# A change to a kernel

A Trainium2 kernel in raw Bass. Each change is traced through the code before it is run; then its result is given, and at the end why.

## The inputs

From the reference program:

~~~python
kernel_name = 'mk_gnn_ffn_d4_gnn_r16_f70b1a'
~~~

The reference program's inputs, by name, type and shape:

~~~text
x: float32 [3125, 256]
src: int32 [103125]
dst: int32 [103125]
edge_attr_64: float32 [103125, 64]
edge_type_8: int32 [103125]
edge_weight: float32 [103125]
node_type_4: int32 [3125]
L0_gnn_w: float32 [256, 256]
L0_gnn_b: float32 [256]
L0_ffn_sW1: float32 [256, 256]
L0_ffn_sb1: float32 [256]
L0_ffn_sW2: float32 [256, 128]
L0_ffn_sb2: float32 [128]
L0_ffn_sW3: float32 [128, 256]
L0_ffn_sb3: float32 [256]
L0_ffn_eW1: float32 [4, 256, 128]
L0_ffn_eb1: float32 [4, 128]
L0_ffn_eW2: float32 [4, 128, 64]
L0_ffn_eb2: float32 [4, 64]
L0_ffn_eW3: float32 [4, 64, 256]
L0_ffn_eb3: float32 [4, 256]
L0_ffn_gW: float32 [256, 4]
L0_ffn_gb: float32 [4]
L1_gnn_k_linears: float32 [4, 256, 256]
L1_gnn_q_linears: float32 [4, 256, 256]
L1_gnn_v_linears: float32 [4, 256, 256]
L1_gnn_a_linears: float32 [4, 256, 256]
L1_gnn_relation_att: float32 [8, 4, 64, 64]
L1_gnn_relation_msg: float32 [8, 4, 64, 64]
L1_gnn_relation_pri: float32 [8, 4]
L1_gnn_skip: float32 [4]
L1_ffn_gamma: float32 [256]
L1_ffn_beta: float32 [256]
L1_ffn_Wr: float32 [256, 8]
L1_ffn_br: float32 [8]
L1_ffn_W1: float32 [8, 256, 512]
L1_ffn_b1: float32 [8, 512]
L1_ffn_W2: float32 [8, 512, 256]
L1_ffn_b2: float32 [8, 256]
L2_gnn_Wq: float32 [256, 256]
L2_gnn_Wk: float32 [256, 256]
L2_gnn_Wv: float32 [256, 256]
L2_gnn_W1: float32 [64, 256]
L2_gnn_b1: float32 [256]
L2_gnn_W2: float32 [256, 8]
L2_gnn_b2: float32 [8]
L2_gnn_Wo: float32 [256, 256]
L2_gnn_bo: float32 [256]
L2_ffn_Wr: float32 [256, 8]
L2_ffn_br: float32 [8]
L2_ffn_ln_g: float32 [8, 256]
L2_ffn_ln_b: float32 [8, 256]
L2_ffn_W1: float32 [8, 256, 1024]
L2_ffn_b1: float32 [8, 1024]
L2_ffn_W2: float32 [8, 1024, 256]
L2_ffn_b2: float32 [8, 256]
L3_gnn_W: float32 [256, 256]
L3_gnn_a_src: float32 [256]
L3_gnn_a_dst: float32 [256]
L3_gnn_bias: float32 [256]
L3_ffn_Wr: float32 [256, 8]
L3_ffn_br: float32 [8]
L3_ffn_W1: float32 [8, 256, 256]
L3_ffn_b1: float32 [8, 256]
L3_ffn_g1: float32 [8, 256]
L3_ffn_be1: float32 [8, 256]
L3_ffn_m1: float32 [8, 256]
L3_ffn_v1: float32 [8, 256]
L3_ffn_W2: float32 [8, 256, 256]
L3_ffn_b2: float32 [8, 256]
L3_ffn_g2: float32 [8, 256]
L3_ffn_be2: float32 [8, 256]
L3_ffn_m2: float32 [8, 256]
L3_ffn_v2: float32 [8, 256]
L3_ffn_Wo: float32 [8, 256, 256]
L3_ffn_bo: float32 [8, 256]
~~~

## The kernel

This version passes the check below. Parts that the changes do not touch are left out, as marked.

~~~python
from contextlib import ExitStack
import numpy as np
import concourse.bass as bass
from concourse import mybir
F32 = mybir.dt.float32
BF16 = mybir.dt.bfloat16
I32 = mybir.dt.int32
ACT = mybir.ActivationFunctionType
ALU = mybir.AluOpType
AX = mybir.AxisListType
P = 128
NODES, EDGES, D = 3125, 103125, 256
KK = D // P
# ... lines 14 to 28 left out
RUN = 2
SLOT_BATCH, SLOT_UNIT = 16, 8
SLOTS = 864
SLOT_BATCHES = SLOTS // SLOT_BATCH
# ... lines 33 to 80 left out
def setup(k):
# ... lines 82 to 84 left out
    k.ident_b = nc.alloc_sbuf_tensor("ident_b", [P, P], BF16)
# ... lines 86 to 94 left out
    k.slot_tile = nc.alloc_sbuf_tensor("slot_tile", [1, SLOTS // RUN], I32)
# ... lines 96 to 153 left out
def align_edges(k):
# ... lines 155 to 160 left out
    tile_dram = nc.dram_tensor("slot_tiles", [1, places // RUN], I32, kind="Internal").ap()
    flag_dram = nc.dram_tensor("chunk_flags", [2, places], F32, kind="Internal").ap()
    with k.phase() as ph:
# ... lines 164 to 170 left out
        tile_i = ph.sb("tile_i", [P, Q // RUN], I32)
# ... lines 172 to 186 left out
        with nc.Block() as block:
# ... lines 188 to 199 left out
            def _(dve):
                step = Chain(dve, chained)
                dve.wait_ge(consts, 3)
                dve.tensor_copy(k.ident_b[:, :], k.ident[:, :])
# ... lines 204 to 212 left out
                step(dve.tensor_scalar(count[:, :], count[:, :], float(RUN * P - 1), None, ALU.add))
# ... lines 214 to 218 left out
                step(dve.scalar_tensor_tensor(shift[:, :], groups[:, :], -float(RUN * P), ends[:, 0:T], ALU.mult, ALU.add))
# ... lines 220 to 235 left out
                step(dve.tensor_copy(tile_i[:, :], tile[:, ::RUN]))
# ... lines 237 to 262 left out
                B = SLOT_BATCH
# ... lines 264 to 288 left out
            def _(sp):
# ... lines 290 to 293 left out
                sp.dma_start(k.slot_tile[0:1, :], tile_dram[:, 0:SLOTS // RUN]).then_inc(loaded, 16)
# ... lines 295 to 316 left out
QUAD = 32
# ... lines 318 to 327 left out
class EdgeMLP:
    def __init__(self, k, ph):
        self.k = k
        F = 64
        self.w1, self.w2 = ph.sb("edge_w1", [2 * F, D]), ph.sb("edge_w2", [P, KK, QUAD])
# ... lines 333 to 343 left out
    def load_weights(self, sp):
# ... lines 345 to 350 left out
        for q in range(JOBS):
            sp.dma_start(self.b2[q * QUAD:q * QUAD + 8, :], a["L2_gnn_b2"]).then_inc(self.w_in, 16)
# ... lines 353 to 359 left out
    def store(self, sp, b, u):
        sp.wait_ge(self.r_out, b + 2)
        for q in range(JOBS):
            edges = bass.ds(b * (JOBS * JOB) + q * JOB, JOB)
            sp.dma_start(self.k.edge_bias[:, edges], self.res[q * QUAD:q * QUAD + 8, u, :]).then_inc(self.stored[u], 16)
# ... lines 365 to 372 left out
    def result(self, pe, b):
        pe.wait_ge(self.h_out, b * (2 * JOBS) + (2 * JOBS + HIDDEN_BANKS))
        pe.wait_ge(self.r_out, b + 1)
        for kk in range(KK):
            for q in range(JOBS):
                ins = pe.matmul(self.r_ps[q * QUAD:(q + 1) * QUAD, 0:JOB], self.w2[:, kk, :], self.hid[:, q, kk, :],
# ... lines 379 to 658 left out
        earlier = ph.sb("earlier", [P, P])
        lane = ph.sb("lane", [P, 1])
        before = ph.sb("before", [P, 2, BATCH])
# ... lines 662 to 865 left out
def gate_weights(k, logits, gates, experts, kind, bias=None, chosen=None):
# ... lines 867 to 870 left out
    with k.phase() as ph:
# ... lines 872 to 878 left out
        with nc.Block() as block:
# ... lines 880 to 894 left out
            def _(dve):
                step = Chain(dve, chained)
                def spread(v):
                    return v[:, :].unsqueeze(2).to_broadcast(shape)
                def exponentials(values, n):
                    step(dve.tensor_reduce(top[:, :], values, AX.X, ALU.max))
                    dve.tensor_tensor(work[:, :, :], values, spread(top), ALU.subtract).then_inc(exp_in, 1)
                    dve.wait_ge(exps, n)
                def divide(out):
                    step(dve.tensor_reduce(total[:, :], work[:, :, :], AX.X, ALU.add))
                    step(dve.reciprocal(total[:, :], total[:, :]))
                    step(dve.tensor_tensor(out, work[:, :, :], spread(total), ALU.mult))
# ... lines 907 to 1098 left out
def assign_slots(k, d, xn, chosen, gates, second_part, out_bias):
    nc = k.nc
    E, NB = d.experts, d.blocks
    with k.phase() as ph:
# ... lines 1103 to 1110 left out
        V, NU, HALVES = 2 * TILES, d.units, 32.0
# ... lines 1112 to 1114 left out
        second, empty, node, unused = (ph.sb(n, [P, NU]) for n in ("second", "empty", "node", "unused"))
# ... lines 1116 to 1120 left out
        with nc.Block() as block:
# ... lines 1122 to 1157 left out
            def _(dve):
# ... lines 1159 to 1212 left out
                step(dve.tensor_scalar(second[:, :], visit_of, HALVES, None, ALU.is_gt))
                step(dve.tensor_scalar(empty[:, :], visit_of, 0.5, None, ALU.is_lt))
                step(dve.scalar_tensor_tensor(node[:, :], second[:, :], -HALVES, visit_of, ALU.mult, ALU.add))
# ... lines 1216 to 1218 left out
                step(dve.scalar_tensor_tensor(node[:, :], second[:, :], float(NPAD), node[:, :], ALU.mult, ALU.add))
                step(dve.tensor_tensor(empty[:, :], empty[:, :], unused[:, :], ALU.mult))
                step(dve.tensor_tensor(d.target[:, :], node[:, :], empty[:, :], ALU.add))
def expert_blocks(k, d, first_part):
    nc = k.nc
    E, C, H, NB = d.experts, d.chunks, d.hidden, d.blocks
# ... lines 1225 to 1337 left out
                    dve.wait_ge(turned, s + 1)
                    if not d.affine:
                        dve.tensor_copy(xT[:, :, :], t_ps[:, :, :]).then_inc(xT_full, 1)
                        return
                    dve.wait_ge(w1_in[u], turn * 16 + 16)
                    for kk in range(KK):
                        at = d.affine_at + 2 * kk
                        ins = dve.tensor_scalar(xT[:, kk, :], t_ps[:, kk, :], w1[:, u, at:at + 1], w1[:, u, at + 1:at + 2],
                                                ALU.mult, ALU.add)
                    ins.then_inc(xT_full, 1)
                def results(s, u, turn, left):
                    if left > 1:
                        keep_rows(s + 2, u, turn + 1)
                    dve.wait_ge(stored[u], turn * 32)
                    e = expert_of(dve, reg, s)
                    for h in range(2):
                        dve.wait_ge(out_full, s * 2 + (h + 5))
                        dve.tensor_tensor(res[:, u, h, :], outs[h][:, 0:D], b2[:, bass.ds(e, 1), :].rearrange("p o d -> p (o d)"),
                                          ALU.add).then_inc(out_out, 1)
                keep_rows(0, 0, 0)
                keep_rows(1, 1, 0)
                dve.wait_ge(w2_in, 16 * (1 + E))
                blocks(dve, results)
def combine_visits(k, d):
    GROUPS = TILES // UNROLL
    with k.phase() as ph:
        got = ph.sb("got", [P, 2, TILES, D])
        got_in = [ph.sem(f"got_in{g}") for g in range(GROUPS)]
        added = ph.sem("added")
        with k.nc.Block() as block:
            def load(eng, n):
                for g in range(GROUPS):
                    rows = d.visits[n * NPAD + g * GROUP:n * NPAD + (g + 1) * GROUP, :]
                    eng.dma_start(got[:, n, g * UNROLL:(g + 1) * UNROLL, :], rows.rearrange("(t p) d -> p t d", p=P)
                                  ).then_inc(got_in[g], 16)
            @block.sync
            def _(sp):
                load(sp, 0)
            @block.scalar
            def _(act):
                load(act, 1)
            @block.vector
            def _(dve):
                for g in range(GROUPS):
                    dve.wait_ge(got_in[g], 16 * 2)
                    for n in range(2):
                        if n == 1:
                            dve.wait_ge(added, (2 * g + 1) * UNROLL)
                        for t in range(g * UNROLL, (g + 1) * UNROLL):
                            xt = k.x[:, t, :]
                            dve.scalar_tensor_tensor(xt, got[:, n, t, :], d.gates[:, n, t:t + 1], xt, ALU.mult, ALU.add
                                                     ).then_inc(added, 1)
def sparse_mixture(k, xn, chosen, gates, experts, hidden, parts, out_bias, affine):
    with k.phase() as ph:
        d = Dispatch(k, ph, experts, hidden, affine)
        assign_slots(k, d, xn, chosen, gates, parts[1], out_bias)
        expert_blocks(k, d, parts[0])
        combine_visits(k, d)
def routed(k, xn, xT, router, experts, logits):
    with k.phase() as ph:
        wr = ph.sb("router", [P, KK, experts])
        def load(sp, sem):
            sp.dma_start(wr[:, :, :], router).then_inc(sem, 16)
            return 16
        def evacuate(dve, t, product, stage, step):
            return dve.tensor_copy(logits[:, bass.ds(t, 1), :], product[:, 0, 0:experts])
        node_tiles(k, ph, xn, experts, load, wr, evacuate, xT=xT)
def load_small(k, pairs):
    with k.phase() as ph:
        loaded = ph.sem("loaded")
        with k.nc.Block() as block:
            @block.sync
            def _(sp):
                for dst, src in pairs:
                    sp.dma_start(dst, src).then_inc(loaded, 16)
                sp.wait_ge(loaded, 16 * len(pairs))
def attention_pass(k, table, qs, heads, sums, bias=None):
    nc = k.nc
    H, B, HD, NB, U = heads, SLOT_BATCH, D // heads, SLOT_BATCHES, SLOT_UNIT
    W, R, E = H * (HD + 1), B * H, U * P
# ... lines 1418 to 1423 stand in the diff
    with k.phase() as ph:
        staged = ph.sb("index_staged", [P, 2, B], I32)
        rows = ph.sb("rows", [P, 4, U, 2 * D])
        rel, spread = ph.sb("rel", [P, 2, E], BF16), ph.sb("spread", [P, 4, U, P], BF16)
        hot = ph.sb("hot", [P, 2, U, P])
        messages = ph.sb("messages", [P, 2, U, H, HD + 1])
        sc, below = ph.sb("sc", [P, 2, B, H]), ph.sb("below_max", [P, B, H])
        same, in_first, in_last = (ph.sb(n, [R, w]) for n, w in (("same", P + 1), ("in_first", P), ("in_last", P)))
        top, joined_in = ph.sb("top", [R, P]), ph.sb("joined_in", [R, 2])
        link, cont = ph.sb("link", [1, 2, H * JOINS]), ph.sb("cont", [1, 2, B])
        ends, merged = ph.sb("ends", [1, 2, H, JOINS]), ph.sb("merged", [1, 2, H, JOINS])
        joins, newest = ph.sb("joins", [1, 2, B, H]), ph.sb("newest", [1, H])
        kept, share = ph.sb("kept", [1, H]), ph.sb("share", [1, H])
        one, less = ph.sb("one", [1, 1]), ph.sb("less", [1, H])
        q_ps = [ph.ps(f"q{n}", [P, RUN, D]) for n in range(QUERY_BANKS)]
        hot_ps = ph.ps("hot_ps", [P, HALF_U, P])
        sum_ps = [ph.ps(f"sum{n}", [P, 512]) for n in range(2)]
# ... lines 1441 to 1446 stand in the diff
        rows_in = [[ph.sem(f"rows_in{n}_{h}") for h in range(2)] for n in range(4)]
        go, spread_full, q_full, q_out, hot_full, hot_out = (
            ph.sem(n) for n in ("go", "spread_full", "q_full", "q_out", "hot_full", "hot_out"))
        reduced, bias_full, scored, s_full, scanned, ends_full, ends_out = (
            ph.sem(n) for n in ("reduced", "bias_full", "scored", "s_full", "scanned", "ends_full", "ends_out"))
        joined, joins_full, joins_out, topped, top_full = (
            ph.sem(n) for n in ("joined", "joins_full", "joins_out", "topped", "top_full"))
        share_in, share_out, change_full, lowered, exp_out = (
            ph.sem(n) for n in ("share_in", "share_out", "change_full", "lowered", "exp_out"))
        weighted, summed, added, rescaled, chained, linked = (
            ph.sem(n) for n in ("weighted", "summed", "added", "rescaled", "chained", "linked"))
        pieced = ph.sem("pieced")
        cleared, turning, loading = ph.sem("cleared"), ph.sem("turning"), ph.sem("loading")
        if bias is not None:
            bias_rows = ph.sb("bias_rows", [R, 2, P])
        LAST = NB // TURN - 1
        def batches(eng, body):
            for u in range(TURN):
                body((0, u), u == 0, NB)
            with eng.Fori(1, LAST) as i:
                for u in range(TURN):
                    body((i, u), False, NB)
            for u in range(TURN):
                body((LAST, u), False, TURN - 1 - u)
        def number(t):
            return t[0] * TURN + t[1]
        def later(t, n):
            return t[0] + (t[1] + n) // TURN, (t[1] + n) % TURN
        def both_turns(t, each):
            return t[0] * each + each
        with nc.Block() as block:
            @block.sync
            def _(sp):
                start = sp.alloc_register(ph._name("first_edge"))
                def load_rel(t, n):
                    b = number(t)
                    sp.wait_ge(spread_full, b * 2 + (n + 1))
                    sp.dma_start(rel[:, n, :], k.slot_rel[:, bass.ds(b * (2 * E) + n * E, E)].to_broadcast([P, E])
                                 ).then_inc(rel_in[n], 16)
                def load_bias(t):
                    b, u = number(t), t[1]
                    sp.wait_ge(bias_full, b + 1)
                    sp.sem_inc(loading, 1)
                    for j in range(B):
                        sp.reg_load(start, k.slot_start[0:1, bass.ds(b * B + j, 1)])
                        at = nc.snap(start, min_val=0, max_val=EDGES)
                        sp.dma_start(bias_rows[j * H:(j + 1) * H, u, :], bias[:, bass.ds(at, P)]).then_inc(bias_in[u], 16)
                def load_pens(t):
                    b = number(t)
                    sp.wait_ge(topped, b + 1)
                    sp.sem_inc(loading, 1)
                    for pen, pens in zip((same, in_first, in_last), k.slot_pens):
                        per_head = pens[:, bass.ds(b * (2 * E), 2 * E)].rearrange("o (j e) -> (o j) e", j=B)
                        sp.dma_start(pen[0:R, 0:P], per_head.unsqueeze(1).to_broadcast([B, H, P])).then_inc(pens_in, 16)
                    by_head = k.batch_links[bass.ds(b, 1), 0:2 * LINK_HEADS * JOINS].rearrange("o (n m) -> o n m", n=2)
                    sp.dma_start(link[0:1, :, :], by_head[:, :, 0:H * JOINS]).then_inc(pens_in, 16)
                    sp.dma_start(cont[0:1, :, :].rearrange("o n i -> o (n i)"),
                                 k.batch_links[bass.ds(b, 1), 2 * LINK_HEADS * JOINS:LINKS]).then_inc(pens_in, 16)
                def load(t, first, left):
                    after, second = later(t, 1), later(t, 2)
                    if left > 1:
                        load_rel(second, 0)
                        load_rel(second, 1)
                    if left:
                        load_pens(after)
                    if left > 1 and bias is not None:
                        load_bias(second)
                load_rel((0, 0), 0)
                load_rel((0, 0), 1)
                if bias is not None:
                    load_bias((0, 0))
                load_pens((0, 0))
                load_rel((0, 1), 0)
                load_rel((0, 1), 1)
                if bias is not None:
                    load_bias((0, 1))
                batches(sp, load)
            @block.gpsimd
            def _(pool):
                def gather(t, first, left):
                    b, u = number(t), t[1]
                    pool.wait_ge(index_staged, b + 1)
                    for g in range(GROUPS):
                        n, h = g // 4, g // 2 % 2
                        if g % 2 == 0:
                            pool.wait_ge(weighted, b * 4 + (n * 2 + h + 1))
                            if n == h == 1:
                                pool.wait_ge(pieced, b * PIECES + PIECES)
                        if not first:
                            if g == 3:
                                pool.wait_ge(s_full, b)
                            if g == 4:
                                pool.wait_ge(ends_full, b)
                            if g == 6:
                                pool.wait_ge(joins_full, b)
                            if g == 7:
                                pool.wait_ge(top_full, b)
                        pool.sem_inc(gathering, 1)
                        for j in range(g % 4 * RUN, (g % 4 + 1) * RUN):
                            pool.indirect_dma_start(
                                out=rows[:, u * 2 + n, j, :], out_offset=None, in_=table,
                                in_offset=bass.IndirectOffsetOnAxis(ap=staged[:, u, n * U + j:n * U + j + 1], axis=0)
                            ).then_inc(rows_in[u * 2 + n][h], 16)
                batches(pool, gather)
            @block.scalar
            def _(act):
                def stage(t):
                    act.activation(staged[:, t[1], :], index[:, bass.ds(number(t) * B, B)], ACT.Copy
                                   ).then_inc(index_staged, 1)
                def keep_hot(t, n, h):
                    b = number(t)
                    act.wait_ge(hot_full, b * 4 + (n * 2 + h + 9))
                    if h == 0:
                        act.wait_ge(summed, b * GROUPS + (n + 1) * (GROUPS // 2))
                    act.activation(hot[:, n, h * HALF_U:(h + 1) * HALF_U, :], hot_ps[:, :, :], ACT.Copy
                                   ).then_inc(hot_out, 1)
                def keep_ends(t):
                    act.wait_ge(ends_full, number(t) + 1)
                    lasts, firsts = (ends_ps[:, n * R:(n + 1) * R].rearrange("o (j h) -> o h j", h=H) for n in range(2))
                    act.activation(ends[0:1, 0, :, 1:], lasts, ACT.Copy).then_inc(ends_out, 1)
                    act.activation(ends[0:1, 1, :, 1:], firsts[:, :, ::-1], ACT.Copy).then_inc(ends_out, 1)
                def exponentials(t, n):
                    act.wait_ge(summed, number(t) * GROUPS + (n + 1) * (GROUPS // 2))
                    act.activation(messages[:, n, :, :, HD], below[:, n * U:(n + 1) * U, :], ACT.Exp).then_inc(exp_out, 1)
                def batch(t, first, left):
                    b, u = number(t), t[1]
                    keep_ends(t)
                    keep_hot(t, 0, 0)
                    keep_hot(t, 0, 1)
                    act.wait_ge(joined, b + 1)
                    act.activation(ends[0:1, 0, :, 0], merged[0:1, 0, :, B], ACT.Copy).then_inc(ends_out, 1)
                    act.wait_ge(joins_full, b + 1)
                    act.activation(joined_in[:, :], joins_ps, ACT.Copy).then_inc(joins_out, 1)
                    act.wait_ge(share_in, b + 1)
                    act.activation(share[0:1, :], kept[0:1, :], ACT.Exp).then_inc(share_out, 1)
                    act.wait_ge(lowered, b + 1)
                    exponentials(t, 0)
                    exponentials(t, 1)
                    if left > 1:
                        for n in range(2):
                            for h in range(2):
                                act.wait_ge(rows_in[u * 2 + n][h], both_turns(t, 16 * HALF_U))
                        act.sem_inc(go, 1)
                        stage(later(t, 2))
                    keep_hot(t, 1, 0)
                    keep_hot(t, 1, 1)
                    act.wait_ge(exp_out, b * 2 + 2)
                    for j in range(HALF_U + OWN, U):
                        for h in range(H):
                            act.activation(messages[:, 1, j, h, 0:HD], rows[:, u * 2 + 1, j, D + h * HD:D + (h + 1) * HD],
                                           ACT.Copy, scale=messages[:, 1, j, h, HD:HD + 1]).then_inc(pieced, 1)
                act.wait_ge(cleared, 5)
                for u in range(2):
                    stage((0, u))
                batches(act, batch)
            @block.tensor
            def _(pe):
                tiles = [pe.alloc_register(ph._name(f"query_tile{n}")) for n in range(2)]
                pe.sem_inc(summed, GROUPS)
                pe.sem_inc(hot_full, 8)
                pe.sem_inc(bias_full, 2)
                pe.wait_ge(cleared, 5)
                def queries(t, g):
                    b, n = number(t), g // (GROUPS // 2)
                    reg = tiles[g % 2]
                    pe.reg_load(reg, k.slot_tile[0:1, bass.ds(b * GROUPS + g, 1)])
                    tile = nc.snap(reg, min_val=0, max_val=TILES - 1)
                    if g % (GROUPS // 2) == 0:
                        pe.wait_ge(spread_full, b * 2 + (n + 3))
                    pe.wait_ge(q_out, b * GROUPS + (g + 1))
                    for r in range(RUN):
                        for m in range(3):
                            ins = pe.matmul(q_ps[g % QUERY_BANKS][:, r, :], spread[:, t[1] * 2 + n, g * RUN % U + r, :],
                                            qs[:, bass.ds(tile, 1), m, :], start=m == 0, stop=m == 2)
                    ins.then_inc(q_full, 1)
                def turn_hot(t, n, h):
                    pe.wait_ge(hot_out, number(t) * 4 + (n * 2 + h + 1))
                    for j in range(HALF_U):
                        ins = pe.matmul(hot_ps[:, j, :], spread[:, t[1] * 2 + n, h * HALF_U + j, :], k.ident_b[:, :],
                                        start=True, stop=True)
                    ins.then_inc(hot_full, 1)
                def add_up(t, g):
                    b, n = number(t), g // (GROUPS // 2)
                    if g * RUN % HALF_U == 0:
                        half = g * RUN // HALF_U
                        pe.wait_ge(hot_out, b * 4 + (half + 2))
                        pe.wait_ge(weighted, b * 4 + (half + 9))
                        if half == 3:
                            pe.wait_ge(pieced, b * PIECES + 3 * PIECES)
                    pe.wait_ge(added, b * GROUPS + (g + 1))
                    for r in range(RUN):
                        j = g * RUN % U + r
                        ins = pe.matmul(sum_ps[g % 2][:, 0:W], hot[:, n, j, :],
                                        messages[:, n, j, :, :].rearrange("p h d -> p (h d)"),
                                        start=r == 0, stop=r == RUN - 1)
                    ins.then_inc(summed, 1)
                def turn_bias(t):
                    b, u = number(t), t[1]
                    pe.wait_ge(rescaled, b)
                    pe.wait_ge(bias_in[u], both_turns(t, 16 * B))
                    pe.sem_inc(turning, 1)
                    pe.transpose(bias_ps, bias_rows[:, u, :], k.ident[0:R, 0:R]).then_inc(bias_full, 1)
                def turn_scores(t):
                    pe.wait_ge(reduced, number(t) * REDUCED + 1)
                    pe.wait_ge(scored, number(t) + 1)
                    pe.sem_inc(turning, 1)
                    pe.transpose(s_ps, sc[:, t[1], :, :].rearrange("p j h -> p (j h)"), k.ident[:, :]).then_inc(s_full, 1)
                def turn_ends(t):
                    pe.wait_ge(scanned, number(t) + 1)
                    pe.sem_inc(turning, 1)
                    pe.transpose(ends_ps[:, 0:R], top[:, P - 1:P], k.ident[0:R, 0:R])
                    pe.transpose(ends_ps[:, R:2 * R], top[:, 0:1], k.ident[0:R, 0:R]).then_inc(ends_full, 1)
                def turn_joins(t):
                    pe.wait_ge(joined, number(t) + 1)
                    pe.sem_inc(turning, 1)
                    for n in range(2):
                        ins = pe.matmul(joins_ps[:, n:n + 1], joins[0:1, n, :, :].rearrange("o i h -> o (i h)"), one[0:1, :],
                                        start=True, stop=True)
                    ins.then_inc(joins_full, 1)
                def spread_change(t):
                    b = number(t)
                    pe.wait_ge(share_out, b + 1)
                    pe.wait_ge(hot_out, b * 4 + 2)
                    pe.sem_inc(turning, 1)
                    pe.matmul(change_ps, hot[0:1, 0, 0, :], share[0:1, :], start=True, stop=False)
                    pe.matmul(change_ps, hot[0:1, 0, 0, :], less[0:1, :], start=False, stop=True).then_inc(change_full, 1)
                def turn_tops(t):
# ... lines 1674 to 1681 stand in the diff
                    turn_hot(t, 0, 0)
                    if not first:
                        add_up(before, 5)
# ... lines 1685 to 1695 stand in the diff
                    if left:
                        queries(after, 6)
                    turn_tops(t)
                    if left:
# ... lines 1700 to 1705 stand in the diff
                    add_up(t, 1)
# ... lines 1707 to 1712 stand in the diff
                    add_up(t, 3)
                for g in range(4):
                    queries((0, 0), g)
                if bias is not None:
                    turn_bias((0, 0))
                for g in range(4, GROUPS):
                    queries((0, 0), g)
                for g in range(4):
                    queries((0, 1), g)
                turn_scores((0, 0))
                batches(pe, batch)
                for g in range(4, GROUPS):
                    add_up((LAST, TURN - 1), g)
            @block.vector
            def _(dve):
                tiles = [dve.alloc_register(ph._name(f"sum_tile{g}")) for g in range(GROUPS)]
                step, link_step = Chain(dve, chained), Chain(dve, linked)
                links = 4
                dve.sem_inc(spread_full, 2)
                dve.sem_inc(topped, 1)
                dve.sem_inc(q_out, QUERY_BANKS)
                dve.sem_inc(hot_out, 1)
                dve.sem_inc(weighted, 8)
                dve.sem_inc(pieced, 2 * PIECES)
                dve.sem_inc(added, 2)
                dve.memset(sums[:, :, :, :], 0.0).then_inc(cleared, 1)
                dve.memset(one[0:1, :], 1.0).then_inc(cleared, 1)
                dve.memset(less[0:1, :], -1.0).then_inc(cleared, 1)
                dve.memset(same[:, P:P + 1], -BIG).then_inc(cleared, 1)
                dve.memset(ends[0:1, :, :, :], -BIG).then_inc(cleared, 1)
                dve.wait_ge(cleared, 5)
                dve.sem_inc(ends_out, 1)
                def spread_out(t, n):
                    dve.wait_ge(rel_in[n], number(t) * 16 + 16)
                    dve.wait_ge(hot_full, number(t) * 4 + (n * 2 + 2))
                    dve.tensor_scalar(spread[:, t[1] * 2 + n, :, :].rearrange("p j e -> p (j e)"), rel[:, n, :],
                                      k.lane_col[:, 0:1], None, ALU.is_equal).then_inc(spread_full, 1)
                def multiply(t, g):
                    unit, half = t[1] * 2 + g * RUN // U, g * RUN % U // HALF_U
                    if g * RUN % HALF_U == 0:
                        dve.wait_ge(rows_in[unit][half], both_turns(t, 16 * HALF_U))
                    dve.wait_ge(q_full, number(t) * GROUPS + (g + 1))
                    keys = rows[:, unit, g * RUN % U:g * RUN % U + RUN, 0:D]
                    dve.tensor_tensor(keys, q_ps[g % QUERY_BANKS][:, :, :], keys, ALU.mult).then_inc(q_out, 1)
                def reduce(t, n):
                    b = number(t)
                    dve.wait_ge(q_out, b * GROUPS + ((n + 1) * (GROUPS // 2) + QUERY_BANKS))
                    products = rows[:, t[1] * 2 + n, :, 0:D].rearrange("p j (h d) -> p j h d", h=H)
                    ins = dve.tensor_reduce(sc[:, t[1], n * U:(n + 1) * U, :], products, AX.X, ALU.add)
                    if n == 0:
                        ins.then_inc(reduced, 1)
                    elif bias is None:
                        ins.then_inc(scored, 1)
                    else:
                        ins.then_inc(reduced, 1)
                        dve.wait_ge(reduced, b * 2 + 2)
                        dve.wait_ge(bias_full, b + 3)
                        dve.tensor_tensor(sc[:, t[1], :, :], sc[:, t[1], :, :], bias_ps.rearrange("p (j h) -> p j h", h=H), ALU.add
                                          ).then_inc(scored, 1)
                def tile_of(t, g):
                    dve.reg_load(tiles[g], k.slot_tile[0:1, bass.ds(number(t) * GROUPS + g, 1)])
                def add(t, g):
                    b = number(t)
                    tile = nc.snap(tiles[g], min_val=0, max_val=TILES - 1)
                    mine = sums[:, bass.ds(tile, 1), :, :].rearrange("p a h d -> p (a h d)")
                    dve.wait_ge(summed, b * GROUPS + (GROUPS + g + 1))
                    if g == 0:
                        dve.wait_ge(rescaled, b + 1)
                    dve.wait_ge(added, b * GROUPS + (g + 2))
                    dve.tensor_tensor(mine, mine, sum_ps[g % 2][:, 0:W], ALU.add).then_inc(added, 1)
                def scan_chunks(t):
                    b = number(t)
                    step.base, step.n = b, 0
                    dve.wait_ge(pens_in, b * 80 + 80)
                    dve.wait_ge(s_full, b + 1)
                    step(dve.tensor_tensor_scan(top[:, :], same[:, 0:P], s_ps, -BIG, ALU.add, ALU.max))
                    dve.tensor_tensor_scan(top[:, ::-1], same[:, P:0:-1], top[:, ::-1], -BIG, ALU.add, ALU.max
                                           ).then_inc(scanned, 1)
                def join_chunks(t):
                    b = number(t)
# ... lines 1793 to 1835 left out
                def batch(t, first, left):
                    before, after, second = later(t, -1), later(t, 1), later(t, 2)
                    if not first:
                        add(before, 2)
                    if left:
                        spread_out(after, 1)
                    if not first:
                        add(before, 3)
                    if left:
                        multiply(after, 0)
# ... lines 1846 to 1848 left out
                    if left:
                        multiply(after, 1)
                    if not first:
                        add(before, 5)
                    if left:
                        multiply(after, 2)
                    raise_tops(t)
                    if left:
                        multiply(after, 3)
                    if not first:
                        add(before, 6)
                    if left:
                        reduce(after, 0)
# ... lines 1862 to 1867 left out
                    if left > 1:
                        spread_out(second, 0)
# ... lines 1870 to 1874 left out
                    if left:
                        for g in range(4, GROUPS):
                            multiply(after, g)
                        reduce(after, 1)
# ... lines 1879 to 1885 left out
                    if left:
                        scan_chunks(after)
# ... lines 1888 to 1899 left out
def normalized_sums(k, sums, heads, out):
    HD = D // heads
# ... lines 1902 to 1913 left out
def typed_tables(k, xn, kinds, qs, table):
    nc, a = k.nc, k.a
    HD = D // L1_HEADS
    PAIR = 2 * P
    TURNS = (TILES + 1) // 2
    with k.phase() as ph:
# ... lines 1920 to 1929 left out
        kv_ps, q_ps = ph.ps("kv", [P, 2, KK, PAIR]), ph.ps("q", [P, 2, D])
# ... lines 1931 to 1945 left out
        with nc.Block() as block:
# ... lines 1947 to 2001 left out
            def _(dve):
# ... lines 2003 to 2015 left out
                def pair(t, more):
# ... lines 2017 to 2021 left out
                    split(step, dve, q_ps[:, :, :], rest[:, :, :], [qs[:, bass.ds(t * 2, 2), m, :] for m in range(3)])
# ... lines 2023 to 2033 left out
            def _(pe):
# ... lines 2035 to 2042 left out
                def pair(t, more):
# ... lines 2044 to 2054 left out
                    for h in range(2):
                        for kk in range(KK):
                            for y in range(TYPES):
                                ins = pe.matmul(q_ps[:, h, :], masked[:, kk, y, h * P:(h + 1) * P], weights[:, 2, y, kk, :],
# ... lines 2059 to 2078 left out
def layer1_gnn(k):
    nc, a = k.nc, k.a
    H, HD = L1_HEADS, D // L1_HEADS
    table = nc.dram_tensor("l1_kv", [RELS * (TILES + 1) * P, 2 * D], F32, kind="Internal").ap()
    with k.phase() as ph:
# ... lines 2084 to 2110 left out
        qs = ph.sb("queries", [P, TILES + 1, 3, D], BF16)
        with k.phase() as inner:
            xn = inner.sb("xn", [P, TILES + 1, D])
            normalize(k, k.x, xn)
            typed_tables(k, xn, kinds, qs, table)
        sums = ph.sb("sums", [P, TILES, H, HD + 1])
        attention_pass(k, table, qs, H, sums)
# ... lines 2118 to 2133 left out
def layer2_gnn(k):
    nc, a = k.nc, k.a
    H = 8
    HD = D // H
    table = nc.dram_tensor("l2_kv", [NPAD, 2 * D], F32, kind="Internal").ap()
    with k.phase() as ph:
        sums = ph.sb("sums", [P, TILES, H, HD + 1])
        with k.phase() as outer:
            qs = outer.sb("queries", [P, TILES, 3, D], BF16)
            k.slot_start = outer.sb("slot_start", [1, SLOTS], I32)
            with k.phase() as middle:
# ... lines 2145 to 2152 left out
                def evacuate(dve, t, product, stage, step):
                    scale = float(1.0 / np.sqrt(HD))
                    query = product[:, 1, 0:D]
                    part = [qs[:, bass.ds(t, 1), m, :].rearrange("p a d -> p (a d)") for m in range(3)]
# ... lines 2157 to 2166 left out
            attention_pass(k, table, qs, H, sums, bias=k.edge_bias)
# ... lines 2168 to 2181 left out
def gat_pass(k, table, dst_scores, sums):
    nc = k.nc
    B, NB, U = SLOT_BATCH, SLOT_BATCHES, SLOT_UNIT
    ROW, W, E = D + 2, D + 3, U * P
    GROUPS, HALF_U = B // RUN, U // 2
    TURN = 2
    index = k.slot_index
    with k.phase() as ph:
        nodes, rest = ph.sb("nodes", [P, TILES, NODE_COLS], BF16), ph.sb("rest", [P, TILES])
        staged = ph.sb("index_staged", [P, 2, B], I32)
        rows = ph.sb("rows", [P, 4, U, ROW])
        rel, spread = ph.sb("rel", [P, 2, E], BF16), ph.sb("spread", [P, 4, U, P], BF16)
        hot = ph.sb("hot", [P, 2, U, P])
        messages = ph.sb("messages", [P, 2, U, W])
# ... lines 2196 to 2206 left out
        bank = ph.ps("small", [P, 512])
        s_ps, top_ps = bank[0:B, 0:P], bank[:, P:P + B]
        ends_ps, joins_ps, change_ps = bank[0:1, 2 * P:2 * P + 2 * B], bank[0:B, 0:2], bank[:, 2:3]
# ... lines 2210 to 2239 left out
        with nc.Block() as block:
# ... lines 2241 to 2271 left out
            def _(pool):
                def gather(t, first, left):
                    b, u = number(t), t[1]
                    pool.wait_ge(index_staged, b + 1)
                    for g in range(GROUPS):
# ... lines 2277 to 2287 left out
                        for j in range(g % 4 * RUN, (g % 4 + 1) * RUN):
                            pool.indirect_dma_start(
                                out=rows[:, u * 2 + n, j, :], out_offset=None, in_=table,
                                in_offset=bass.IndirectOffsetOnAxis(ap=staged[:, u, n * U + j:n * U + j + 1], axis=0)
# ... lines 2292 to 2294 left out
            def _(act):
# ... lines 2296 to 2309 left out
                def exponentials(t, n):
                    act.wait_ge(summed, number(t) * GROUPS + (n + 1) * (GROUPS // 2))
                    at = slice(n * U, (n + 1) * U)
# ... lines 2313 to 2341 left out
            def _(pe):
# ... lines 2343 to 2346 left out
                def edge_nodes(t, g):
# ... lines 2348 to 2355 left out
                    for r in range(RUN):
                        j = g * RUN + r
                        ins = pe.matmul(node_ps[t[1]][:, j * NODE_COLS:(j + 1) * NODE_COLS], spread[:, t[1] * 2 + n, j % U, :],
                                        nodes[:, bass.ds(tile, 1), :], start=True, stop=True)
                    ins.then_inc(nodes_full, 1)
                def turn_hot(t, n, h):
                    pe.wait_ge(hot_out, number(t) * 4 + (n * 2 + h + 1))
                    for j in range(HALF_U):
                        ins = pe.matmul(hot_ps[:, j, :], spread[:, t[1] * 2 + n, h * HALF_U + j, :], k.ident_b[:, :],
                                        start=True, stop=True)
                    ins.then_inc(hot_full, 1)
                def add_up(t, g):
                    b, n = number(t), g // (GROUPS // 2)
                    if g * RUN % HALF_U == 0:
                        half = g * RUN // HALF_U
# ... lines 2371 to 2373 left out
                    for r in range(RUN):
                        j = g * RUN % U + r
                        ins = pe.matmul(sum_ps[g % 2][:, 0:W], hot[:, n, j, :], messages[:, n, j, :],
                                        start=r == 0, stop=r == RUN - 1)
# ... lines 2378 to 2405 left out
                def batch(t, first, left):
                    before, after = later(t, -1), later(t, 1)
# ... lines 2408 to 2422 left out
                    if left:
                        for g in range(4):
                            edge_nodes(after, g)
                    turn_hot(t, 1, 1)
                    if left:
                        for g in range(4, GROUPS):
                            edge_nodes(after, g)
                    for g in range(4):
                        add_up(t, g)
                    if left:
                        turn_scores(after)
# ... lines 2434 to 2440 left out
            def _(dve):
# ... lines 2442 to 2460 left out
                def spread_out(t, n):
                    dve.wait_ge(rel_in[n], number(t) * 16 + 16)
                    dve.wait_ge(hot_full, number(t) * 4 + (n * 2 + 2))
                    dve.tensor_scalar(spread[:, t[1] * 2 + n, :, :].rearrange("p j e -> p (j e)"), rel[:, n, :],
# ... lines 2465 to 2533 left out
                def weigh(t, n):
                    b, u = number(t), t[1]
                    dve.wait_ge(exp_out, b * 4 + (n * 2 + 2))
                    dve.tensor_tensor(messages[:, n, :, D + 1], messages[:, n, :, D], loops[:, u, n * U:(n + 1) * U], ALU.mult)
# ... lines 2538 to 2542 left out
                def batch(t, first, left):
                    before, after, second = later(t, -1), later(t, 1), later(t, 2)
                    if left:
                        spread_out(after, 1)
# ... lines 2547 to 2555 left out
                    if left > 1:
                        spread_out(second, 0)
# ... lines 2558 to 2569 left out
                    if left:
                        score(after)
                    add(t, 2)
                    add(t, 3)
                    if left:
                        scan_chunks(after)
# ... lines 2576 to 2838 left out
~~~

## The check

Each version is built for the chip and then run in the instruction-level simulator with its race detector on. The run must end, and the outputs must be finite and agree with the reference within bounds. A version can fail by a data race, a semaphore race, a deadlock, NaN or inf, wrong values, a read of memory that it has not written, or a refusal by the build. The simulator fills memory that was never written with NaN and refuses most reads of bytes that still belong to an earlier tile. The race detector takes semaphore waits and drains, with what follows from them, as order. Queue order serves between TensorE's matmuls and transposes, except in the row-tile case below; on another engine it does not order a compute instruction's write after an earlier compute instruction's read, whatever the distance. It also counts as data races, when nothing orders them, two engines on one PSUM bank and 32-partition quadrant, reads included; two matmuls from different row tiles of one tiling mode into one bank and quadrant; and two Pool instructions in which different Q7 cores both read or both write the same 16 partitions, the cores being counted from each operand's start partition. A wait on an engine's compute instruction covers its earlier compute instructions. Most reads of SBUF or PSUM bytes last written under another tensor's name are refused, padding included.

## Change 1, to the kernel above

~~~diff
--- before.py
+++ after.py
@@ -1418,6 +1418,7 @@
     GROUPS, HALF_U = B // RUN, U // 2
     TURN, QUERY_BANKS = 2, 4
     PIECES = 16
+    IDLE_PRODUCTS = 5
     OWN = HALF_U - PIECES // H
     REDUCED = 1 if bias is None else 2
     index = k.slot_index
@@ -1441,6 +1442,7 @@
         bank = ph.ps("small", [P, 512])
         s_ps, bias_ps, top_ps = bank[0:R, 0:P], bank[:, P:P + R], bank[:, P:P + R]
         ends_ps, joins_ps, change_ps = bank[0:1, 2 * P:2 * P + 2 * R], bank[0:R, 0:2], bank[:, 2:2 + H]
+        idle_ps = bank[QUAD:2 * QUAD, 2 * P:4 * P]
         index_staged, gathering = ph.sem("index_staged"), ph.sem("gathering")
         rel_in = [ph.sem(f"rel_in{n}") for n in range(2)]
         pens_in, bias_in = ph.sem("pens_in"), [ph.sem(f"bias_in{u}") for u in range(2)]
@@ -1674,8 +1676,12 @@
                     pe.wait_ge(topped, number(t) + 2)
                     pe.sem_inc(turning, 1)
                     pe.transpose(top_ps, top[:, :], k.ident[0:R, 0:R]).then_inc(top_full, 1)
+                def keep_busy(t):
+                    for j in range(IDLE_PRODUCTS):
+                        pe.matmul(idle_ps, k.ident_b[:, 0:QUAD], qs[:, 0, 0, :], start=True, stop=True)
                 def batch(t, first, left):
                     before, after, second = later(t, -1), later(t, 1), later(t, 2)
+                    keep_busy(t)
                     turn_ends(t)
                     if not first:
                         add_up(before, 4)
@@ -1685,11 +1691,13 @@
                     turn_hot(t, 0, 1)
                     if left:
                         queries(after, 4)
+                    keep_busy(t)
                     turn_joins(t)
                     if not first:
                         add_up(before, 6)
                     if left:
                         queries(after, 5)
+                    keep_busy(t)
                     spread_change(t)
                     if not first:
                         add_up(before, 7)
@@ -1700,6 +1708,7 @@
                         queries(after, 7)
                     turn_hot(t, 1, 0)
                     turn_hot(t, 1, 1)
+                    keep_busy(t)
                     if left and bias is not None:
                         turn_bias(after)
                     add_up(t, 0)
@@ -1707,6 +1716,7 @@
                     if left > 1:
                         for g in range(4):
                             queries(second, g)
+                    keep_busy(t)
                     if left:
                         turn_scores(after)
                     add_up(t, 2)
~~~

### Trace

1. The hunks, in order.
- Adds `IDLE_PRODUCTS = 5`.
- Adds `idle_ps = bank[QUAD:2 * QUAD, 2 * P:4 * P]`: bank `small`, partitions 32 to 63, columns 256 to 511.
- Adds `keep_busy`: five matmuls into `idle_ps`, reading `k.ident_b[:, 0:QUAD]` and `qs[:, 0, 0, :]`, with no wait and no increment. First call before `turn_ends(t)`.
- Calls before `turn_joins(t)` and before `spread_change(t)`.
- Call before `turn_bias(after)`.
- Call before `turn_scores(after)`.

2. Legality. The stationary operand is [128, 32] bf16, the moving one [128, 256] bf16 and the output [32, 256] fp32 inside the 512-column bank. The Trainium skill, "TensorE: Matmul & The Clock Gate", allows an output starting at partition 32 as a column tile. `ident_b` is written in `align_edges`, and `qs` in an earlier phase under the same name `queries`. No space is added.

3. Who else uses quadrant 1 (partitions 32 to 63) of `small`? Layer 2 has H = 8, so R = 16 × 8 = 128. `L1_HEADS` is left out.
- `s_ps = bank[0:R, 0:P]`: read by the first scan on VectorE; covers quadrant 1 once R > 32.
- `joins_ps = bank[0:R, 0:2]`: read by ScalarE.
- `bias_ps`, `top_ps`, `change_ps`: all 128 partitions, whatever R is.
- `ends_ps`: partition 0 only, so quadrant 0 and no clash.

Columns 256 to 511 of quadrant 1 overlap none of these bytes. The Trainium skill, "PSUM — Partial Sum Buffer", says that two engines on one bank and quadrant collide even at disjoint columns, and the check counts that as a data race. Each call therefore needs an order against these readers.

4. First call, batch (0, 0), b = 0. The TensorE prologue ends with `turn_scores((0, 0))`, whose transpose does `.then_inc(s_full, 1)`. Next come the five idle matmuls, and only after them `pe.wait_ge(scanned, number(t) + 1)` inside `turn_ends`. On VectorE, `scan_chunks` does `dve.wait_ge(s_full, b + 1)` and reads `s_ps` in `tensor_tensor_scan(top[:, :], same[:, 0:P], s_ps, ...)`.
- Does the scan wait for the idle matmuls? `s_full` ≥ 1 covers the transpose and the matmuls before it. The idle ones come later, and `pens_in` belongs to DMA.
- Do the idle matmuls wait for the scan? The only printed TensorE wait on it is `scanned` ≥ 1, which now stands behind them.
- The VectorE prologue call of `scan_chunks` is among the left-out lines. Still, `scanned` ≥ 1 is required by `turn_ends` at b = 0, so that scan runs, and no TensorE wait lies between `turn_scores((0, 0))` and `keep_busy`.

With R = 128, a TensorE write and a VectorE read meet unordered on `small`, quadrant 1.

5. First call, middle trip, b = 10. The end of batch 9 runs `turn_scores(after)`, `add_up(t, 2)` and `add_up(t, 3)`. For g = 2, `g * RUN % HALF_U` = 4 % 4 = 0, half = 1: waits `hot_out` ≥ 39, `weighted` ≥ 46, `added` ≥ 75. For g = 3: `added` ≥ 76. Less the preset 2, `added` ≥ 76 means 74 adds, up to `add(t, 1)` of batch 9. `add(before, 2)` opens the next VectorE batch, and the place of `add(t, 1)` relative to `scan_chunks(after)` is left out. This trip stays undecided; step 4 does not depend on it.

6. Third call, before `spread_change`. `turn_joins` increments `joins_full`, and ScalarE then reads `joins_ps` after `act.wait_ge(joins_full, b + 1)`. At b = 0, `add_up(before, 6)` is skipped, and `queries(after, 5)` waits only on `q_out` ≥ 14. The wait that covers the ScalarE read is `pe.wait_ge(share_out, b + 1)`, inside `spread_change` and so after the idle matmuls. `q_out` ≥ 14 less the preset 4 means 10 multiplies, up to `multiply(after, 1)`. That comes before `raise_tops(t)`, and the body that waits on `joins_out` is left out. No printed line orders this pair.

7. Remaining calls. The second follows `turn_ends` with `scanned` met, so `s_ps` is done, and the ScalarE reader `keep_ends` is in quadrant 0. The fourth follows `turn_tops`; the VectorE reader of `top_ps` is left out. The fifth follows `turn_bias(after)`. VectorE reads `bias_ps` after `bias_full` ≥ b + 3, and the covering `pe.wait_ge(scored, ...)` sits inside `turn_scores`, behind the call. An unordered pair is possible there too.

8. Values. `start=True` clears written-bits only in quadrant 1. The two-matmul group on `change_ps` has no idle matmul between its parts, and nobody reads `idle_ps`. Semaphore counts are unchanged, so no new wait cycle arises.

9. Forecast. The first fault should be the bank and quadrant conflict of step 4, between the idle matmuls of batch (0, 0) and the scan reading `s_ps`. It lacks order on every schedule, in layer 2 at the latest, and in layer 1 if R exceeds 32. Steps 6 and 7 give later conflicts of the same kind. A data race report is expected.

Verdict before the run: it fails with a data race (chance of passing: 4 in 100).

### Result

The version failed with a data race.

~~~text
PsumBankConflict: PSUM bank conflict (core 0): DVE READ(small_391) and the earlier PE WRITE(small_391) both use PSUM bank 7, partitions 32-63, and nothing orders them: the earlier instruction is PE instruction #4903 and engine DVE is only synchronized with PE instructions through #4898.
Prior Instruction I-6752 :  PE Matmult out=[dt.float32@small_391_set+16640:[[512, 32], [1, 256]]] in=[dt.bfloat16@queries_317_set:[[19968, 128], [1, 256]], dt.bfloat16@ident_b_set:[[128, 128], [1, 32]]] start_tensor_calc=True stop_tensor_calc=True tile_size=(128, 32) tile_position=(0, 32) 
Current Instruction I-8631 : DVE TensorScalarPtr wait:S[s_full_416]>=1 out=[dt.float32@top_372_set:[[128, 64], [1, 128]]] in=[dt.float32@same_369_set:[[129, 64], [1, 128]], -100000000000000000000000000000000000000, dt.float32@small_391_set:[[512, 64], [1, 128]]] op0=AluOpType.add reverse0=False op1=AluOpType.max reverse1=False apply_transpose=False is_tensor_scalar_addr=False is_scalar_tensor_tensor=True is_tensor_tensor_scan=True negate_second_output=False  update:S[chained_434]++1
~~~

## Trying a fix

Step 4: DVE, holding `s_full` ≥ 1, is synchronized through PE #4898; idle product #4903 writes partitions 32-63, which the 64-partition scan reads. Idle products must follow the last quadrant-1 reader: `scanned`, `share_out`, `rescaled`, `scored`. This also mends steps 6 and 7.

~~~diff
--- before.py
+++ after.py
@@ -1682,6 +1682,6 @@
                 def batch(t, first, left):
                     before, after, second = later(t, -1), later(t, 1), later(t, 2)
+                    turn_ends(t)
                     keep_busy(t)
-                    turn_ends(t)
                     if not first:
                         add_up(before, 4)
@@ -1698,4 +1698,5 @@
                     if left:
                         queries(after, 5)
+                    pe.wait_ge(share_out, number(t) + 1)
                     keep_busy(t)
                     spread_change(t)
@@ -1709,4 +1710,5 @@
                     turn_hot(t, 1, 0)
                     turn_hot(t, 1, 1)
+                    pe.wait_ge(rescaled, number(t) + 1)
                     keep_busy(t)
                     if left and bias is not None:
@@ -1717,4 +1719,6 @@
                         for g in range(4):
                             queries(second, g)
+                    if left:
+                        pe.wait_ge(scored, number(after) + 1)
                     keep_busy(t)
                     if left:
~~~

Every idle group now stands behind the reads of the quadrant's last product, and each later reader waits on a TensorE increment behind the group. The `share_out` and `scored` waits repeat ones that follow at once, so they add no cycle. The `rescaled` wait repeats that of `turn_bias`, but is new in layer 1 and in the last batch. The left-out rescaling likely needs from TensorE only work that it issues before this wait. That is the main risk; a pass is likely. Chance of passing: 87 in 100.

The patched version passed the check.

The run confirms that the four moved or guarded idle groups and the second one are ordered; the patched version was not run on a chip. This is a cure. Four groups now follow waits whose stalls they could have filled, and before `turn_scores` in layer 1, where nothing reads `bias_ps`, `scored` adds more order than the quadrant needs. That `rescaled` covers the `top_ps` and `change_ps` reads was guessed from left-out lines; no run tested a hunk alone.

## Why change 1 failed

The deciding rule is in the Trainium skill, "PSUM — Partial Sum Buffer": two engines on one bank and quadrant need an order, even at disjoint columns. Before the change, TensorE's next write to `small` stood behind the `scanned` wait. By that page, a chip would raise `PSUM_COLLISION` (status 1004) with mostly wrong reads wherever the two overlap in time (not run).

The trace in hindsight. Step 4 decided it and holds. The result settles the doubt of steps 3 and 9: R is 64 in the reported pass, so quadrant 1 is covered, likely in layer 1, earlier than step 4's R = 128 case. Step 4 inferred the left-out prologue call of `scan_chunks`, and the message confirms that such a scan runs.

Step 5 (39, 46, 75, 76) and step 6 (14, 10 multiplies) recount correctly but rested on left-out lines, as did step 7's fourth call. No message reported those later pairs, and the patched version orders them too, so its pass does not show which of them would have raced.

To carry over. When filler matmuls are added, list every ScalarE and VectorE access to the same PSUM bank and 32-partition quadrant, unused columns notwithstanding. Check that each filler stands after a wait that covers the last such access and before the increment that releases the next one.
